# Handover of the conv result to the attention stage: first two batches passed on chip, new token-to-partition layout, shared buffer for the V weights

A Trainium2 kernel in raw Bass, reviewed for correctness before it was run.

## The reference

~~~python
import numpy as np
import jax
import jax.numpy as jnp
def _softmax(x, axis=-1):
    return jax.nn.softmax(x, axis=axis)
def _gelu(x):
    return jax.nn.gelu(x, approximate=True)
def _silu(x):
    return jax.nn.silu(x)
def _sigmoid(x):
    return jax.nn.sigmoid(x)
def _layernorm(x, axis=-1, eps=1e-05):
    m = jnp.mean(x, axis=axis, keepdims=True)
    v = jnp.var(x, axis=axis, keepdims=True)
    return (x - m) / jnp.sqrt(v + eps)
def _scatter_add(tgt, idx, src, axis=0):
    return tgt.at[idx].add(src)
def _segment_sum(src, seg, n):
    return jax.ops.segment_sum(src, seg, n)
kernel_name = 'mk_lm_tower_d1_tok_ids1024_r4_413bc0'
def setup_inputs(seed: int=0):
    np.random.seed(seed)
    _w = jnp.asarray
    def _rec_inputs():
        import jax
        import jax.numpy as jnp
        _rk = jax.random.key(seed)
        x = jax.random.randint(jax.random.fold_in(_rk, 1), (8, 512), 0, 500, jnp.int32)
        return x
    x = _rec_inputs()
    def _L0_tok_setup():
        import jax, jax.numpy as jnp
        import numpy as np
        DIM = 256
        MAX_SEQ_LEN = 500
        KERNEL = 31
        B, N = (32, 500)
        key = jax.random.key(seed)
        k1, k2, k3, k4 = jax.random.split(key, 4)
        x = jax.random.randint(k1, (B, N), 0, MAX_SEQ_LEN)
        embed_table = jax.random.normal(k2, (MAX_SEQ_LEN, DIM), dtype=jnp.float32)
        bound = 1.0 / np.sqrt(KERNEL)
        conv_w = jax.random.uniform(k3, (DIM, 1, KERNEL), minval=-bound, maxval=bound, dtype=jnp.float32)
        conv_b = jax.random.uniform(k4, (DIM,), minval=-bound, maxval=bound, dtype=jnp.float32)
        return {'x': x, 'embed_table': embed_table, 'conv_w': conv_w, 'conv_b': conv_b}
    _L0_tok_all = _L0_tok_setup()
    _L0_tok_in = {k: v for k, v in _L0_tok_all.items() if k in ('embed_table', 'conv_w', 'conv_b')}
    del _L0_tok_all
    def _L0_attn_setup():
        import jax, jax.numpy as jnp
        import numpy as np
        HEADS = 16
        DIM_HEAD = 64
        SCALE = DIM_HEAD ** (-0.5)
        key = jax.random.key(seed)
        k1, k2, k3 = jax.random.split(key, 3)
        B, N, D = (4, 2048, 256)
        inner = HEADS * DIM_HEAD
        x = jax.random.normal(k1, (B, N, D), dtype=jnp.float32)
        w_qkv = jax.random.normal(k2, (D, 3 * inner), dtype=jnp.float32) * D ** (-0.5)
        w_out = jax.random.normal(k3, (inner, D), dtype=jnp.float32) * inner ** (-0.5)
        b_out = jnp.zeros((D,), dtype=jnp.float32)
        return {'x': x, 'w_qkv': w_qkv, 'w_out': w_out, 'b_out': b_out}
    _L0_attn_all = _L0_attn_setup()
    _L0_attn_in = {k: v for k, v in _L0_attn_all.items() if k in ('w_qkv', 'w_out', 'b_out')}
    del _L0_attn_all
    def _L0_ffn_setup():
        import jax, jax.numpy as jnp
        import numpy as np
        N_EMBD = 256
        EXPERT_SIZES = [(4, 256), (4, 512)]
        TOP_K = 2
        B, S = (1, 512)
        WIDTHS = []
        for count, size in EXPERT_SIZES:
            WIDTHS += [size] * count
        OFFSETS = np.concatenate([[0], np.cumsum(WIDTHS)]).astype(np.int64)
        E = len(WIDTHS)
        TOTAL_W = int(OFFSETS[-1])
        MAX_W = max(WIDTHS)
        def _stack_experts(w1, w2):
            W1e, W2e = ([], [])
            for e in range(E):
                off, wd = (int(OFFSETS[e]), WIDTHS[e])
                pad = MAX_W - wd
                W1e.append(jnp.pad(w1[:, off:off + wd], ((0, 0), (0, pad))))
                W2e.append(jnp.pad(w2[off:off + wd, :], ((0, pad), (0, 0))))
            return (jnp.stack(W1e), jnp.stack(W2e))
        key = jax.random.key(seed)
        k1, k2, k3, k4 = jax.random.split(key, 4)
        x = jax.random.normal(k1, (B, S, N_EMBD), jnp.float32)
        router_w = jax.random.normal(k2, (E, N_EMBD), jnp.float32) * 0.02
        w1 = jax.random.truncated_normal(k3, -3.0, 3.0, (N_EMBD, TOTAL_W), jnp.float32) * 0.02
        w2 = jax.random.truncated_normal(k4, -3.0, 3.0, (TOTAL_W, N_EMBD), jnp.float32) * 0.02
        return {'x': x, 'router_w': router_w, 'w1': w1, 'w2': w2}
    _L0_ffn_all = _L0_ffn_setup()
    _L0_ffn_in = {k: v for k, v in _L0_ffn_all.items() if k in ('router_w', 'w1', 'w2')}
    del _L0_ffn_all
    return {'x': x, 'L0_tok_embed_table': _L0_tok_in['embed_table'], 'L0_tok_conv_w': _L0_tok_in['conv_w'], 'L0_tok_conv_b': _L0_tok_in['conv_b'], 'L0_attn_w_qkv': _L0_attn_in['w_qkv'], 'L0_attn_w_out': _L0_attn_in['w_out'], 'L0_attn_b_out': _L0_attn_in['b_out'], 'L0_ffn_router_w': _L0_ffn_in['router_w'], 'L0_ffn_w1': _L0_ffn_in['w1'], 'L0_ffn_w2': _L0_ffn_in['w2']}
def reference(x, L0_tok_embed_table, L0_tok_conv_w, L0_tok_conv_b, L0_attn_w_qkv, L0_attn_w_out, L0_attn_b_out, L0_ffn_router_w, L0_ffn_w1, L0_ffn_w2):
    import jax
    import jax.numpy as jnp
    def _L0_tok_ref(x, embed_table, conv_w, conv_b):
        import jax, jax.numpy as jnp
        import numpy as np
        DIM = 256
        MAX_SEQ_LEN = 500
        KERNEL = 31
        B, N = (32, 500)
        y = embed_table[x]
        y = jnp.transpose(y, (0, 2, 1))
        y = jax.lax.conv_general_dilated(y, conv_w, window_strides=(1,), padding='SAME', dimension_numbers=('NCH', 'OIH', 'NCH'), feature_group_count=DIM)
        y = y + conv_b[None, :, None]
        return jnp.transpose(y, (0, 2, 1))
    def _L0_attn_ref(x, w_qkv, w_out, b_out):
        import jax, jax.numpy as jnp
        import numpy as np
        HEADS = 16
        DIM_HEAD = 64
        SCALE = DIM_HEAD ** (-0.5)
        B, N, D = x.shape
        h, d = (HEADS, DIM_HEAD)
        qkv = x @ w_qkv
        q, k, v = jnp.split(qkv, 3, axis=-1)
        def to_heads(t):
            return t.reshape(B, N, h, d).transpose(0, 2, 1, 3).reshape(B * h, N, d)
        q, k, v = map(to_heads, (q, k, v))
        q = jax.nn.softmax(q * SCALE, axis=-1)
        k = jax.nn.softmax(k, axis=-2)
        context = jnp.einsum('bnd,bne->bde', q, k)
        out = jnp.einsum('bde,bnd->bne', context, v)
        out = out.reshape(B, h, N, d).transpose(0, 2, 1, 3).reshape(B, N, h * d)
        return out @ w_out + b_out
    def _L0_ffn_ref(x, router_w, w1, w2):
        import jax, jax.numpy as jnp
        import numpy as np
        N_EMBD = 256
        EXPERT_SIZES = [(4, 256), (4, 512)]
        TOP_K = 2
        B, S = (1, 512)
        WIDTHS = []
        for count, size in EXPERT_SIZES:
            WIDTHS += [size] * count
        OFFSETS = np.concatenate([[0], np.cumsum(WIDTHS)]).astype(np.int64)
        E = len(WIDTHS)
        TOTAL_W = int(OFFSETS[-1])
        MAX_W = max(WIDTHS)
        def _stack_experts(w1, w2):
            W1e, W2e = ([], [])
            for e in range(E):
                off, wd = (int(OFFSETS[e]), WIDTHS[e])
                pad = MAX_W - wd
                W1e.append(jnp.pad(w1[:, off:off + wd], ((0, 0), (0, pad))))
                W2e.append(jnp.pad(w2[off:off + wd, :], ((0, pad), (0, 0))))
            return (jnp.stack(W1e), jnp.stack(W2e))
        b, s, d = x.shape
        xf = x.reshape(-1, d)
        logits = xf @ router_w.T
        probs = jax.nn.sigmoid(logits.astype(jnp.float32))
        topw, sel = jax.lax.top_k(probs, TOP_K)
        topw = topw / (topw.sum(-1, keepdims=True) + 1e-20)
        topw = topw.astype(x.dtype)
        onehot = sel[:, :, None] == jnp.arange(E)[None, None, :]
        combine = jnp.sum(topw[:, :, None] * onehot, axis=1)
        W1e, W2e = _stack_experts(w1, w2)
        h = jnp.einsum('td,edw->tew', xf, W1e)
        h = jnp.square(jax.nn.relu(h))
        y = jnp.einsum('tew,ewd->ted', h, W2e)
        out = jnp.einsum('ted,te->td', y, combine)
        return out.reshape(b, s, d)
    h = _L0_tok_ref(x, L0_tok_embed_table, L0_tok_conv_w, L0_tok_conv_b)
    h = h + _L0_attn_ref(_layernorm(h, axis=-1), L0_attn_w_qkv, L0_attn_w_out, L0_attn_b_out)
    h = h + _L0_ffn_ref(_layernorm(h, axis=-1), L0_ffn_router_w, L0_ffn_w1, L0_ffn_w2)
    return h
_drawn_inputs = setup_inputs
def setup_inputs(seed=0):
    import zlib
    import numpy as np
    out = dict(_drawn_inputs(seed))
    spreads = {'L0_attn_b_out': (0.0, 0.1)}
    factors = {}
    for name, (base, spread) in spreads.items():
        noise = np.random.default_rng([zlib.crc32(name.encode()), seed]).standard_normal(out[name].shape)
        drawn = base * np.exp(spread * noise) if base else spread * noise
        out[name] = jnp.asarray(drawn.astype(out[name].dtype))
    for name, factor in factors.items():
        out[name] = (out[name] * factor).astype(out[name].dtype)
    return out
~~~

## The kernel before

This version passed the check below.

Parts that the change does not touch are left out, as marked.

~~~python
from contextlib import ExitStack
import concourse.bass as bass
from concourse import mybir
F32 = mybir.dt.float32
F32R = mybir.dt.float32r
BF16 = mybir.dt.bfloat16
I32 = mybir.dt.int32
U32 = mybir.dt.uint32
ALU = mybir.AluOpType
ACT = mybir.ActivationFunctionType
AX = mybir.AxisListType.X
P = 128
BATCHES, SEQ, DIM = 8, 512, 256
TOKENS = BATCHES * SEQ
TAPS = 31
PAD = TAPS // 2
HEADS, DH = 16, 64
INNER = HEADS * DH
SCALE = DH ** -0.5
EPS = 1e-5
BLK = 32
CG = P // BLK
NBLK = SEQ // BLK
GROUPS = DIM // CG
SETS = GROUPS // 4
WIN = 2 * BLK
PITCH = 64
KC = DIM // P
TT = SEQ // P
PAIRS = INNER // P
COLS = P // TT
EXPERTS = 8
NARROW_W, MAXW = 256, 512
WIDTHS = [NARROW_W] * 4 + [MAXW] * 4
NARROW = sum(w == NARROW_W for w in WIDTHS)
FC = MAXW // P
TOPK = 2
QROWS = TOKENS + P
FILLER_ROW = EXPERTS * QROWS
ROW = DIM + 2
TILES = 72
AHEAD = 2
TABLE = TILES + AHEAD
SLOTS = 8
TOTAL_W = sum(WIDTHS)
class Batch:
    def __init__(self, n, par, half):
        self.n, self.par, self.half = n, par, half
    def nth(self, per, k):
        return self.n * per + k
    def is_first(self, count):
        return isinstance(self.n, int) and self.n < count
class Dispatch:
    def __init__(self, sbuf, sem):
# ... lines 55 to 70 left out
def unless_none(fn):
    def part(b, *args):
        if b is not None:
            fn(b, *args)
    return part
def on_all(vector):
    return vector.partition_broadcast(P)
def tower(nc, x, embeddings, conv_w, conv_b, w_qkv, w_out, b_out, router_w, w1, w2, out):
    top = ExitStack()
    with top:
        bank = [top.enter_context(nc.psum_tensor(f"bank{i}", [P, 512], F32)) for i in range(8)]
        def sem(name):
            return top.enter_context(nc.semaphore(name))
        def sbuf(stack, name, shape, dt=F32):
            return stack.enter_context(nc.sbuf_tensor(name, shape, dt))
        taps_d = nc.dram_tensor("taps_d", [DIM + 1, PITCH], F32).ap()
        h_d = nc.dram_tensor("h_d", [TOKENS, DIM], F32).ap()
        queue_d = nc.dram_tensor("queue_d", [FILLER_ROW + P, ROW], F32).ap()
        ident = sbuf(top, "ident", [P, P])
        base = sbuf(top, "base", [P, EXPERTS])
        base0 = sbuf(top, "base0", [P, EXPERTS])
        store = sbuf(top, "store", [P, 3, TOTAL_W])
        table = Dispatch(lambda *args: sbuf(top, *args), sem)
        w1_first = sbuf(top, "w1_first", [P, 2, EXPERTS * MAXW], F32R)
        wqk_hi, wqk_lo = (w1_first[:, n].rearrange("p (k n) -> p k n", k=KC) for n in range(2))
        with ExitStack() as early:
            second_half = sbuf(early, "second_half", [P, 2 * EXPERTS * MAXW])[:]
        w1_second = sbuf(top, "w1_second", [P, 2, EXPERTS * MAXW], F32R)
        w1_parts = (w1_first, w1_second)
        w1_hi_ready, w1_lo_ready, w1_zero = (sem(n) for n in ("w1_hi_ready", "w1_lo_ready", "w1_zero"))
        h_stored = [sem(f"h_stored{n}") for n in range(3)]
        raw_in = [sem(f"raw_in{n}") for n in range(4)]
        with ExitStack() as attn_ctx:
            wv_t = sbuf(attn_ctx, "wv_t", [P, PAIRS, DIM])
            wo = sbuf(attn_ctx, "wo", [P, PAIRS, DIM])
            bo_all = sbuf(attn_ctx, "bo_all", [P, DIM])
            with ExitStack() as conv_ctx:
                convolve(nc, conv_ctx, sem, bank, ident, x, embeddings, conv_w, conv_b, w_qkv, w_out, b_out,
                         taps_d, h_d, store, h_stored, second_half, wqk_hi, wqk_lo, wv_t, wo, bo_all)
            with ExitStack() as ctx:
                attend(nc, ctx, sem, bank, ident, base, base0, router_w, w1, w2, h_d, store, h_stored, raw_in,
                       table, queue_d, out, second_half, wqk_hi, wqk_lo, wv_t, wo, bo_all,
                       w1_parts, w1_hi_ready, w1_lo_ready, w1_zero)
        with ExitStack() as ctx:
            experts(nc, ctx, sem, bank, ident, store, raw_in, table, queue_d, out, w1_parts, w1_lo_ready, w1_zero)
def convolve(nc, ctx, sem, bank, ident, x, embeddings, conv_w, conv_b, w_qkv, w_out, b_out,
             taps_d, h_d, store, h_stored, second_half, wqk_hi, wqk_lo, wv_t, wo, bo_all):
    def sbuf(name, shape, dt=F32):
        return ctx.enter_context(nc.sbuf_tensor(name, shape, dt))
    ids = sbuf("ids", [P, BLK], I32)
    rows = second_half.rearrange("p (i c) -> p i c", c=DIM)
    turned = sbuf("turned", [P, 4, 4, NBLK + 1, BATCHES])
    taps = sbuf("taps", [P, KC, TAPS])
    padded = sbuf("padded", [P, KC, PITCH])
    zeros = sbuf("zeros", [1, PITCH])
    windows = sbuf("windows", [P, GROUPS, WIN])
    banded = sbuf("banded", [P, 2, 16, CG, WIN])
    same_ch = sbuf("same_ch", [P, CG])
    head_rows = sbuf("head_rows", [P, 1])
    tail_rows = sbuf("tail_rows", [P, 1])
    cb_all = sbuf("cb_all", [P, DIM])
    h = store[:].rearrange("p a n -> p (a n)")[:, 0:BLK * DIM].rearrange("p (o c) -> p o c", c=DIM)
    wqk = sbuf("wqk", [P, KC, 2 * INNER])
    wv = sbuf("wv", [P, KC, INNER])
    ids_in, taps_in, bias_in, wqk_in, wv_in, wo_in = (sem(n) for n in (
        "ids_in", "taps_in", "bias_in", "wqk_in", "wv_in", "wo_in"))
    taps_out, gathered, zeros_ready = (sem(n) for n in ("taps_out", "gathered", "zeros_ready"))
    windows_in = [sem(f"windows_in{q}") for q in range(4)]
    padded_zero, padded_ready, ident_zero, ident_ready, masks_ready = (sem(n) for n in (
        "padded_zero", "padded_ready", "ident_zero", "ident_ready", "masks_ready"))
    rows_turned, turned_ready, banded_ready, conv_done, conv_added = (sem(n) for n in (
        "rows_turned", "turned_ready", "banded_ready", "conv_done", "conv_added"))
    wqk_hi_ready, wqk_lo_ready, wv_turned, wv_copied = (sem(n) for n in (
        "wqk_hi_ready", "wqk_lo_ready", "wv_turned", "wv_copied"))
    def load_windows(eng, q):
        width = 16 * PITCH
        src = bass.AP(taps_d.tensor, 16 * q * PITCH, [[1, BLK], [GROUPS * PITCH, CG], [1, width]])
        eng.dma_start(windows[:, 16 * q:16 * q + 16, :].rearrange("p g w -> p (g w)"), src
                      ).then_inc(windows_in[q], 16)
    with nc.Block() as block:
        @block.sync
        def _(sp):
            sp.dma_start(ids[:], x).then_inc(ids_in, 16)
            sp.dma_start(taps[:], conv_w.rearrange("(p a) o k -> p a (o k)", a=KC)).then_inc(taps_in, 16)
            sp.wait_ge(zeros_ready, 1)
            sp.dma_start(taps_d[DIM:DIM + 1, :], zeros[:]).then_inc(taps_out, 16)
            sp.wait_ge(padded_ready, 1)
            sp.dma_start(taps_d[0:DIM, :].rearrange("(p a) j -> p a j", a=KC), padded[:]).then_inc(taps_out, 16)
            sp.wait_ge(taps_out, 32)
            load_windows(sp, 0)
            load_windows(sp, 1)
            sp.dma_start(wv[:], w_qkv.rearrange("(k p) n -> p k n", p=P)[:, :, 2 * INNER:3 * INNER]
                         ).then_inc(wv_in, 16)
            sp.dma_start(cb_all[:], on_all(conv_b)).then_inc(bias_in, 16)
            sp.wait_ge(gathered, 16 * BLK)
            sp.dma_start(wqk[:], w_qkv.rearrange("(k p) n -> p k n", p=P)[:, :, 0:2 * INNER]).then_inc(wqk_in, 16)
            sp.dma_start(wo[:], w_out.rearrange("(a p) n -> p a n", p=P)).then_inc(wo_in, 16)
            sp.dma_start(bo_all[:], on_all(b_out)).then_inc(wo_in, 16)
            sp.wait_ge(wo_in, 32)
            sp.wait_ge(conv_added, SETS)
            for b in range(2):
                store_h(sp, h_d, store, b).then_inc(h_stored[b], 16)
        @block.gpsimd
        def _(pool):
            nc.gpsimd.memset(ident[:], 0.0).then_inc(ident_zero, 1)
            pool.wait_ge(ident_zero, 1)
            nc.gpsimd.affine_select(out=ident[:], in_=ident[:], compare_op=ALU.not_equal, fill=1.0, base=0,
                                    pattern=[[-1, P]], channel_multiplier=1).then_inc(ident_ready, 1)
            pool.wait_ge(ids_in, 16)
            for i in range(BLK):
                pool.indirect_dma_start(out=rows[:, BLK - 1 - i, :], out_offset=None, in_=embeddings,
                                        in_offset=bass.IndirectOffsetOnAxis(ap=ids[:, i:i + 1].bitcast(U32), axis=0)
                                        ).then_inc(gathered, 16)
            for k in range(KC):
                pool.wait_ge(wqk_hi_ready, k + 1)
                nc.gpsimd.tensor_tensor(wqk_lo[:, k], wqk[:, k], wqk_hi[:, k].bitcast(F32), ALU.subtract
                                        ).then_inc(wqk_lo_ready, 1)
        @block.scalar
        def _(act):
# ... lines 190 to 204 left out
            for k in range(KC):
                nc.scalar.activation(wqk_hi[:, k], wqk[:, k], ACT.Copy).then_inc(wqk_hi_ready, 1)
            make_banded(2)
            make_banded(3)
        @block.vector
        def _(dve):
# ... lines 211 to 215 left out
            dve.wait_ge(ident_ready, 1)
            nc.vector.tensor_reduce(same_ch[:], ident[:].rearrange("p (i c) -> p c i", c=CG), AX, ALU.add
                                    ).then_inc(masks_ready, 1)
            nc.vector.tensor_reduce(tail_rows[:], ident[:, P - CG * PAD:P], AX, ALU.add).then_inc(masks_ready, 1)
            nc.vector.tensor_reduce(head_rows[:], ident[:, 0:P - CG * PAD], AX, ALU.add).then_inc(masks_ready, 1)
            dve.wait_ge(masks_ready, 3)
            def take_turned(s):
                dve.wait_ge(rows_turned, s + 1)
                src = bank[s % 4][:].rearrange("p (g s b) -> p g s b", g=4, s=NBLK)
                dst = turned[:, s % 4]
                nc.vector.tensor_copy(dst[:, :, 1:NBLK], src[:, :, 1:NBLK])
# ... lines 227 to 229 left out
            def add_bias(s):
                dve.wait_ge(conv_done, s + 1)
                if s == 0:
                    dve.wait_ge(bias_in, 16)
                src = bank[4 + s % 4][:].rearrange("p (g c o) -> p g c o", g=4, c=CG)
                dst = h[:].rearrange("p o (c g) -> p g c o", c=CG)[:, 4 * s:4 * s + 4]
                bias = cb_all[:].rearrange("p (c g) -> p g c", c=CG)[:, 4 * s:4 * s + 4].unsqueeze(3
                    ).to_broadcast([P, 4, CG, BLK])
                nc.vector.tensor_tensor(dst, src, bias, ALU.add).then_inc(conv_added, 1)
            for n in range(4):
                dve.wait_ge(wv_turned, n + 1)
                nc.vector.tensor_copy(wv_t[:, 2 * n:2 * n + 2, :],
                                      bank[n][:].rearrange("p (a k) -> p a k", a=2)).then_inc(wv_copied, 1)
            take_turned(0)
            take_turned(1)
# ... lines 245 to 249 left out
        def _(pe):
            def turn(s):
                if s >= 4:
                    pe.wait_ge(turned_ready, s - 3)
                else:
                    pe.wait_ge(wv_copied, s + 1)
                for g in range(4):
                    last = nc.tensor.transpose(bank[s % 4][:, P * g:P * g + P],
                                               rows.rearrange("p i (c g) -> p g (i c)", c=CG)[:, 4 * s + g],
                                               ident[:])
                last.then_inc(rows_turned, 1)
            def conv(s):
# ... lines 262 to 265 left out
                for g in range(4):
                    o = bank[4 + s % 4][:, P * g:P * g + P]
                    cols = turned[:, s % 4, g].rearrange("p s b -> p (s b)")
                    m = banded[:, (s // 4) % 2, 4 * (s % 4) + g]
                    nc.tensor.matmul(o, cols[:, 0:P], m[:, :, BLK:WIN], start=True, stop=False)
                    last = nc.tensor.matmul(o, cols[:, BATCHES:BATCHES + P], m[:, :, 0:BLK],
                                            start=False, stop=True)
                last.then_inc(conv_done, 1)
            pe.wait_ge(ident_ready, 1)
            pe.wait_ge(wv_in, 16)
            for n in range(4):
                for a in range(2):
                    for k in range(KC):
                        last = nc.tensor.transpose(bank[n][:, 256 * a + P * k:256 * a + P * k + P],
                                                   wv[:, k, P * (2 * n + a):P * (2 * n + a) + P], ident[:])
                last.then_inc(wv_turned, 1)
            pe.wait_ge(gathered, 16 * BLK)
            turn(0)
            turn(1)
            for s in range(SETS):
                if s + 2 < SETS:
                    turn(s + 2)
                conv(s)
def raw_piece(weights, n):
    w1, w2 = weights
    if n < KC:
        return w1.rearrange("(k p) n -> k p n", p=P)[n]
    return w2.rearrange("(h c p) n -> h p c n", p=P, h=2)[n - KC]
def raw_place(store, n):
    return store[:, n % 3] if n < KC else store[:, n % 3].rearrange("p (c n) -> p c n", n=DIM)
def store_h(sp, h_d, store, b):
    rows = store[b::BATCHES].rearrange("p a n -> p (a n)")[:, 0:BLK * DIM]
    return sp.dma_start(h_d.rearrange("(b s o) c -> s b (o c)", b=BATCHES, o=BLK)[:, b], rows)
def piece(store, n, dst):
    r = store[:, n % 3]
    if n < KC:
        own = NARROW * NARROW_W
        return [(r[:, 0:own].rearrange("p (e w) -> p e w", w=NARROW_W),
                 dst[:, 0:NARROW * MAXW].rearrange("p (e w) -> p e w", w=MAXW)[:, :, 0:NARROW_W]),
                (r[:, own:], dst[:, NARROW * MAXW:])]
    r = r.rearrange("p (c n) -> p c n", n=DIM)
    if n == KC:
        return [(r[:, 0:8].rearrange("p (e c) n -> p e (c n)", c=2),
                 dst[:, 0:NARROW * FC].rearrange("p (e c) n -> p e (c n)", c=FC)[:, :, 0:2 * DIM]),
                (r[:, 8:12], dst[:, NARROW * FC:NARROW * FC + 4])]
    return [(r, dst[:, NARROW * FC + 4:])]
def attend(nc, ctx, sem, bank, ident, base, base0, router_w, w1, w2, h_d, store, h_stored, raw_in,
           table, queue_d, out, second_half, wqk_hi, wqk_lo, wv_t, wo, bo_all,
           w1_parts, w1_hi_ready, w1_lo_ready, w1_zero):
    def sbuf(name, shape, dt=F32):
        return ctx.enter_context(nc.sbuf_tensor(name, shape, dt))
    h_in = sbuf("h_in", [P, 2, TT, DIM])
    res = sbuf("res", [P, 2, TT, DIM])
    xn = sbuf("xn", [P, TT, DIM])
    xt_hi = sbuf("xt_hi", [P, 2, KC, SEQ], F32R)
    xt_lo = sbuf("xt_lo", [P, 2, KC, SEQ], F32R)
    q = second_half.rearrange("p (b t n) -> p b t n", b=2, t=TT)
    q_max = sbuf("q_max", [P, 2, 8])
    q_sum = sbuf("q_sum", [P, 2, 8])
    q_inv = sbuf("q_inv", [P, 2, 2 * TT, 8])
    k_negmax = sbuf("k_negmax", [P, PAIRS])
    k_exps = sbuf("k_exps", [P, 2, SEQ])
    k_sum = sbuf("k_sum", [P, 2, PAIRS])
    k_inv = sbuf("k_inv", [P, PAIRS])
    k = sbuf("k", [P, TT, INNER])
    context = sbuf("context", [P, PAIRS, P])
    g = sbuf("g", [P, PAIRS, DIM])
# ... lines 333 to 342 left out
    rstd2 = sbuf("rstd2", [P, TT])
    x2_t = sbuf("x2_t", [P, KC, SEQ])
    logits_t = x2_t[:, 0, 0:P]
    row = sbuf("row", [P, TT, TOPK, ROW])
# ... lines 347 to 351 left out
    best_atf = sbuf("best_atf", [P, TOPK, TT])
    top_sum = sbuf("top_sum", [P, TT])
    which = sbuf("which", [P, TOPK * TT, EXPERTS])
    counted = sbuf("counted", [P, TT * EXPERTS], BF16)
    place = sbuf("place", [P, TT, EXPERTS])
    placed = sbuf("placed", [P, TOPK * TT, EXPERTS])
    slotf = sbuf("slotf", [P, TOPK * TT])
    slot = sbuf("slot", [P, TOPK * TT], U32)
    before = sbuf("before", [P, P], BF16)
    every = sbuf("every", [P, P], BF16)
    expert_no = sbuf("expert_no", [P, EXPERTS])
    token_no = sbuf("token_no", [P, TT])
    loaded = [sem(f"loaded{i}") for i in range(2)]
    stored = [sem(f"stored{i}") for i in range(2)]
    consts_pool, rw_in, rw_turned, rw_copied = (
        sem(n) for n in ("consts_pool", "rw_in", "rw_turned", "rw_copied"))
    ln_chain, stats_ready, var_ready, rstd_ready, xn_ready = (
        sem(n) for n in ("ln_chain", "stats_ready", "var_ready", "rstd_ready", "xn_ready"))
    res_ready, qk_psum, xt_hi_ready, xt_lo_ready, q_chain = (
        sem(n) for n in ("res_ready", "qk_psum", "xt_hi_ready", "xt_lo_ready", "q_chain"))
    q_shifted, q_exp_ready, q_inv_ready, q_ready, k_max_ready = (
        sem(n) for n in ("q_shifted", "q_exp_ready", "q_inv_ready", "q_ready", "k_max_ready"))
    k_exp_ready, k_psum, k_ready, tail_chain, tail_psum = (
        sem(n) for n in ("k_exp_ready", "k_psum", "k_ready", "tail_chain", "tail_psum"))
    ctx_ready, g_ready, m_hi_ready, m_lo_ready, res_added = (
# ... lines 377 to 383 left out
    QK_USES, Q_UNITS, TAIL_USES = 2 + 2 * TT + PAIRS, 2 * TT, 12
    LN_LINKS, Q_LINKS, TAIL_LINKS, BEST_LINKS, ROUTE_LINKS = 1, 2 * Q_UNITS, 2, 6, 15
    def qk_bank(use):
        return bank[use % 3]
    def k_bank(c):
        return bank[3 + c % 2]
    def tail_bank(use):
        return bank[5 + use % 3]
    def steps(engine, step):
        b = [Batch(n, n % 2, n // 2) for n in range(BATCHES)]
        step(None, None, b[0], None)
        step(b[0], None, b[1], None)
        step(b[1], b[0], b[2], None)
        with engine.Fori(1, BATCHES // 2) as i:
            even, odd = Batch(i * 2, 0, i), Batch(i * 2 + 1, 1, i)
            step(even, Batch(i * 2 - 1, 1, i - 1), odd, Batch(i * 2 - 2, 0, i - 1))
            step(odd, even, Batch(i * 2 + 2, 0, i + 1), Batch(i * 2 - 1, 1, i - 1))
        step(None, b[BATCHES - 1], None, b[BATCHES - 2])
        step(None, None, None, b[BATCHES - 1])
    with nc.Block() as block:
        @block.sync
        def _(sp):
            sp.dma_start(rw, router_w).then_inc(rw_in, 16)
            @unless_none
            def load(b):
                if not (b.is_first(2)):
                    sp.wait_ge(xn_ready, b.nth(1, -1))
                    sp.wait_ge(res_ready, b.nth(1, -1))
                if b.is_first(3):
                    sp.wait_ge(h_stored[b.n], 16 if b.n < 2 else 16 * (BATCHES - 2))
                first = b.n * SEQ if isinstance(b.n, int) else (b.n % BATCHES) * SEQ
                sp.dma_start(h_in[:, b.par], h_d[bass.ds(first, SEQ), :].rearrange("(t p) c -> p t c", p=P)
                             ).then_inc(loaded[b.par], 16)
                if b.is_first(2) and b.n == 1:
                    for later in range(2, BATCHES):
                        store_h(sp, h_d, store, later).then_inc(h_stored[2], 16)
                if b.is_first(3) and b.n == 2:
                    for n in range(3):
                        sp.dma_start(raw_place(store, n), raw_piece((w1, w2), n)).then_inc(raw_in[n], 16)
            @unless_none
            def store_h2(b):
                sp.wait_ge(res_added, b.nth(2, 2))
                sp.dma_start(out[bass.ds(b.n * SEQ, SEQ), :].rearrange("(t p) c -> p t c", p=P), res[:, b.par]
                             ).then_inc(stored[b.par], 16)
            def step(b, prev, nxt, old):
                load(nxt)
                store_h2(prev)
            steps(sp, step)
            sp.wait_ge(w1_lo_ready, 1)
            sp.dma_start(raw_place(store, 3), raw_piece((w1, w2), 3)).then_inc(raw_in[3], 16)
            sp.wait_ge(table.filler_ready, 1)
            sp.dma_start(out[TOKENS:TOKENS + P, :], table.filler[:, 0:DIM]).then_inc(table.filled, 16)
            sp.dma_start(queue_d[FILLER_ROW:FILLER_ROW + P, :], table.filler[:]).then_inc(table.filled, 16)
            sp.wait_ge(table.ends_ready, 1)
            for e in range(EXPERTS):
                at = sp.value_load(table.end_i[0:1, e:e + 1], min_val=0, max_val=FILLER_ROW)
                sp.dma_start(queue_d[bass.ds(at, P), :], table.filler[:]).then_inc(table.filled, 16)
            for s in stored:
                sp.wait_ge(s, 16 * BATCHES // 2)
        @block.gpsimd
        def _(pool):
            nc.gpsimd.memset(minus_half[:], -0.5).then_inc(consts_pool, 1)
            nc.gpsimd.memset(before[:], 1.0).then_inc(consts_pool, 1)
            nc.gpsimd.memset(every[:], 1.0).then_inc(consts_pool, 1)
            nc.gpsimd.memset(context[:], 0.0).then_inc(consts_pool, 1)
            nc.gpsimd.iota(expert_no[:], [[1, EXPERTS]], base=0, channel_multiplier=0,
                           allow_small_or_imprecise_dtypes=True).then_inc(consts_pool, 1)
            nc.gpsimd.iota(base0[:], [[QROWS, EXPERTS]], base=0, channel_multiplier=0,
                           allow_small_or_imprecise_dtypes=True).then_inc(consts_pool, 1)
            nc.gpsimd.iota(base[:], [[QROWS, EXPERTS]], base=0, channel_multiplier=0,
                           allow_small_or_imprecise_dtypes=True).then_inc(consts_pool, 1)
            nc.gpsimd.iota(token_no[:], [[P, TT]], base=0, channel_multiplier=1,
                           allow_small_or_imprecise_dtypes=True).then_inc(consts_pool, 1)
            nc.gpsimd.memset(table.filler[:], 0.0).then_inc(table.consts, 1)
            nc.gpsimd.memset(table.upto[:], 1.0).then_inc(table.consts, 1)
            nc.gpsimd.iota(table.tile_no[:], [[1, TABLE]], base=0, channel_multiplier=0,
                           allow_small_or_imprecise_dtypes=True).then_inc(table.consts, 1)
            pool.wait_ge(table.consts, 3)
            nc.gpsimd.affine_select(out=table.upto[:], in_=table.upto[:], compare_op=ALU.is_ge, fill=0.0, base=0,
                                    pattern=[[1, EXPERTS], [-1, EXPERTS]], channel_multiplier=0
                                    ).then_inc(table.consts, 1)
            nc.gpsimd.iota(table.filler[:].bitcast(I32)[:, DIM + 1:ROW], [[1, 1]], base=TOKENS, channel_multiplier=1
                           ).then_inc(table.filler_ready, 1)
            pool.wait_ge(consts_pool, 8)
            nc.gpsimd.affine_select(out=before[:], in_=before[:], compare_op=ALU.is_gt, fill=0.0, base=0,
                                    pattern=[[1, P]], channel_multiplier=-1).then_inc(consts_pool, 1)
            @unless_none
            def residual(b):
                pool.wait_ge(loaded[b.par], (b.half + 1) * 16)
                if not (b.is_first(2)):
                    pool.wait_ge(stored[b.par], b.half * 16)
                    pool.wait_ge(row_ready, b.nth(1, -1))
                nc.gpsimd.tensor_tensor(res[:, b.par], h_in[:, b.par],
                                        bo_all[:].unsqueeze(1).to_broadcast([P, TT, DIM]), ALU.add
                                        ).then_inc(res_ready, 1)
            def root(b, mv, ve, r, ready, mid, done):
                wait_apart(pool, ready, b.nth(1, 1), pool_passed)
                nc.gpsimd.tensor_scalar(ve[:], mv[:, :, 1], EPS, None, ALU.add).then_inc(mid, 1)
                pool.wait_ge(mid, b.nth(1, 1))
                nc.gpsimd.tensor_tensor(r[:], ve[:], minus_half[:], ALU.pow).then_inc(done, 1)
            @unless_none
            def root1(b):
                root(b, mean_var, var_eps, rstd, stats_ready, var_ready, rstd_ready)
            @unless_none
            def root2(b):
                root(b, mean_var2, var_eps2, rstd2, stats2_ready, var2_ready, rstd2_ready)
            @unless_none
            def q_norm(b, u):
                pool.wait_ge(q_inv_ready, b.nth(Q_UNITS, u + 1))
                v = q[:, b.par, u // 2, 512 * (u % 2):512 * (u % 2) + 512].rearrange("p (h d) -> p h d", d=DH)
                nc.gpsimd.tensor_tensor(v, v, q_inv[:, b.par, u].unsqueeze(2).to_broadcast([P, 8, DH]), ALU.mult
                                        ).then_inc(q_ready, 1)
            @unless_none
            def enqueue(b):
                wait_apart(pool, slots_ready, b.nth(1, 1), pool_passed)
                for c in range(TOPK):
                    for t in range(TT):
                        pool.indirect_dma_start(
                            out=queue_d, in_=row[:, t, c, :], in_offset=None,
                            out_offset=bass.IndirectOffsetOnAxis(ap=slot[:, TT * c + t:TT * c + t + 1], axis=0)
                        ).then_inc(queued, 16)
            @unless_none
            def w1_pads(last):
                pool.wait_ge(qk_psum, BATCHES * QK_USES)
                pool.wait_ge(tail_psum, last.nth(TAIL_USES, 2))
                for kk in range(KC):
                    for part in range(2):
                        pad = w1_parts[kk][:, part].bitcast(F32)[:, 0:NARROW * MAXW]
                        nc.gpsimd.memset(pad.rearrange("p (e w) -> p e w", w=MAXW)[:, :, NARROW_W:MAXW], 0.0
                                         ).then_inc(w1_zero, 1)
            def step(b, prev, nxt, old):
# ... lines 515 to 527 left out
                residual(nxt)
            steps(pool, step)
            pool.wait_ge(queued, 16 * TOPK * TT * BATCHES)
        @block.scalar
        def _(act):
# ... lines 533 to 545 left out
            def k_exp(b, c):
# ... lines 547 to 549 left out
                nc.scalar.activation(k_exps[:, c % 2], qk_bank(10 + c)[:], ACT.Exp, bias=k_negmax[:, c:c + 1],
                                     accum_out=k_sum[:, b.par, c:c + 1]).then_inc(k_exp_ready, 1)
            @unless_none
            def k_take(b, c):
# ... lines 554 to 575 left out
            def w1_high(last, kk):
                act.wait_ge(raw_in[kk], 16)
                act.wait_ge(qk_psum, BATCHES * QK_USES)
                act.wait_ge(tail_psum, last.nth(TAIL_USES, 2))
                for src, dst in piece(store, kk, w1_parts[kk][:, 0]):
# ... lines 581 to 623 left out
        def _(dve):
# ... lines 625 to 637 left out
            def ln_stats(b):
                dve.wait_ge(loaded[b.par], (b.half + 1) * 16)
                for t in range(TT):
                    last = nc.vector.bn_stats(stats[:, t], h_in[:, b.par, t])
# ... lines 642 to 646 left out
            def ln_apply(b):
# ... lines 648 to 650 left out
                for t in range(TT):
                    last = nc.vector.tensor_scalar(xn[:, t], h_in[:, b.par, t], mean_var[:, t, 0:1], rstd[:, t:t + 1],
                                                   ALU.subtract, ALU.mult)
                last.then_inc(xn_ready, 1)
            @unless_none
            def xt_low(b, kk):
# ... lines 657 to 669 left out
            def q_total(b, u):
                dve.wait_ge(q_exp_ready, b.nth(Q_UNITS, u + 1))
                v = q[:, b.par, u // 2, 512 * (u % 2):512 * (u % 2) + 512].rearrange("p (h d) -> p h d", d=DH)
                link(nc.vector.tensor_reduce(q_sum[:, u % 2], v, AX, ALU.add), q_chain, b, Q_LINKS,
                     min(2 * u + 3, Q_LINKS))
                nc.vector.reciprocal(q_inv[:, b.par, u], q_sum[:, u % 2]).then_inc(q_inv_ready, 1)
            @unless_none
            def k_max(b, c):
# ... lines 678 to 701 left out
            def add_attention(b):
                dve.wait_ge(res_ready, b.nth(1, 1))
                for n in range(2):
                    dve.wait_ge(tail_psum, b.nth(TAIL_USES, 8 + n))
# ... lines 706 to 830 left out
            space, at = x2_t[:].rearrange("p k n -> p (k n)"), [0]
            def taken(rows, n):
                at[0] += n
                return space[0:rows, at[0] - n:at[0]]
# ... lines 835 to 869 left out
        def _(pe):
# ... lines 871 to 876 left out
            pe.wait_ge(consts_pool, 9)
            def first(b):
                return b.is_first(1)
            def qk_free(b, use):
# ... lines 881 to 891 left out
            TAIL_READS = [(ctx_ready, 2, 1), (ctx_ready, 2, 2), (g_ready, 4, 1), (g_ready, 4, 2),
                          (g_ready, 4, 3), (g_ready, 4, 4), (m_lo_ready, 1, 1), (res_added, 2, 1),
                          (res_added, 2, 2), (x2t_ready, 2, 1), (x2t_ready, 2, 2), (slots_ready, 1, 1)]
            def tail_free(b, use):
# ... lines 896 to 898 left out
                done, per, n = TAIL_READS[prev % TAIL_USES]
                pe.wait_ge(done, b.nth(per, n if prev >= 0 else n - per))
            @unless_none
            def xt(b, kk):
                pe.wait_ge(xn_ready, b.nth(1, 1))
                qk_free(b, kk)
                for t in range(TT):
# ... lines 906 to 1005 left out
            def router_turn(b):
                pe.wait_ge(logits_ready, b.nth(1, 1))
                nc.tensor.transpose(tail_bank(11)[:, 0:P], logits_t, ident[:]).then_inc(tail_psum, 1)
            @unless_none
            def ranks(b):
# ... lines 1011 to 1058 left out
def experts(nc, ctx, sem, bank, ident, store, raw_in, table, queue_d, out, w1_parts, w1_lo_ready, w1_zero):
    def sbuf(name, shape, dt=F32):
        return ctx.enter_context(nc.sbuf_tensor(name, shape, dt))
# ... lines 1062 to 1095 left out
    with nc.Block() as block:
        @block.sync
        def _(sp):
            sp.wait_ge(table.ready, 1)
            sp.wait_ge(table.filled, 16 * (EXPERTS + 2))
            def load(j, u, turn):
                at = sp.value_load(table.row_of[0:1, bass.ds(j, 1)], min_val=0, max_val=FILLER_ROW)
                if turn is not None:
                    sp.wait_ge(added[u % 2], (turn * (SLOTS // 2) + u // 2 + 1) * 16)
                sp.dma_start(rows[:, u], queue_d[bass.ds(at, P), :]).then_inc(rows_in[u], 16)
            for j in range(SLOTS):
                load(j, j, None)
# ... lines 1108 to 1112 left out
        @block.gpsimd
        def _(pool):
            for a in (act_w[:], a_hi[:].bitcast(F32), a_lo[:].bitcast(F32)):
                nc.gpsimd.memset(a[:, :, NARROW_W:MAXW], 0.0).then_inc(halves_zero, 1)
            for w in (w2_hi, w2_lo):
                pad = w[:].bitcast(F32)[:, 0:NARROW * FC].rearrange("p (e c) n -> p e (c n)", c=FC)
                nc.gpsimd.memset(pad[:, :, 2 * DIM:], 0.0).then_inc(pads_zero, 1)
            def add(j, u, pair):
                wait_apart(pool, y_ready, j + 1, pool_passed3)
                if not isinstance(j, int) or j >= 2:
                    wait_apart(pool, added[u % 2], pair * 16, pool_passed3)
                if isinstance(j, int) and 1 <= j <= 2:
                    wait_apart(pool, added[1 - u % 2], 16, pool_passed3)
                elif not isinstance(j, int) or j > 2:
                    differs16 = pool.value_load(table.apart[0:1, bass.ds(j, 1)], min_val=0, max_val=16)
                    wait_apart(pool, added[1 - u % 2], (pair + u % 2 - 1) * 16 + differs16, pool_passed3)
                pool.indirect_dma_start(
                    out=out, in_=y[:, u % 2, :], in_offset=None, compute_op=ALU.add,
                    out_offset=bass.IndirectOffsetOnAxis(ap=rows[:, u, DIM + 1:ROW].bitcast(U32), axis=0)
                ).then_inc(added[u % 2], 16)
            pool.wait_ge(table.ready, 1)
            for j in range(SLOTS):
                add(j, j, j // 2)
# ... lines 1136 to 1138 left out
            for s in added:
                pool.wait_ge(s, 16 * TILES // 2)
        @block.scalar
        def _(act):
            def w2_high(n):
                act.wait_ge(raw_in[n], 16)
                for src, dst in piece(store, n, w2_hi):
                    last = nc.scalar.activation(dst, src, ACT.Copy)
                last.then_inc(w2_hi_ready, 1)
            def x_high(j, u):
                need(act, x_turned, j + 1)
                need(act, up_done, j - 1)
                nc.scalar.activation(x_hi[:, u % 2], bank[u % 2][:, 0:DIM], ACT.Copy).then_inc(x_hi_ready, 1)
            def take_relu(j, u, width):
                need(act, up_done, j + 1)
# ... lines 1154 to 1161 left out
            def take_y(j, u, pair):
                need(act, down_done, j + 1)
                need(act, added[u % 2], pair * 16)
                nc.scalar.activation(y[:, u % 2], bank[6 + u % 2][:, 0:DIM], ACT.Copy).then_inc(y_ready, 1)
            def step(turn, u, width):
                j, pair = turn * SLOTS + u, turn * (SLOTS // 2) + u // 2
# ... lines 1168 to 1284 left out
_INS = ['x', 'L0_tok_embed_table', 'L0_tok_conv_w', 'L0_tok_conv_b', 'L0_attn_w_qkv', 'L0_attn_w_out',
        'L0_attn_b_out', 'L0_ffn_router_w', 'L0_ffn_w1', 'L0_ffn_w2']
def kernel(**inputs):
# ... lines 1288 to 1292 left out
    for name in _INS:
# ... lines 1294 to 1298 left out
        args.append(nc.dram_tensor(f"in_{name}", a.shape, mybir.dt.from_np(a.dtype), kind="ExternalInput").ap())
    out = nc.dram_tensor("out", (TOKENS + P, DIM), F32, kind="ExternalOutput").ap()
# ... lines 1301 to 1304 left out
~~~

## The change

The conv output of batches 0 and 1 no longer goes through DRAM before attention starts. It is copied straight from `store` into `h_in`, which now lives across both stages and serves as the buffer for `wv` while the conv runs. To make that copy contiguous, token `p * TT + t` of a batch now sits on partition `p`, slot `t`, and the loads, the output stores and `token_no` follow this layout. Only batches 2 to 7 are still written to `h_d`, under one `h_stored` semaphore, and the first residual waits for the first layernorm.

~~~diff
--- before.py
+++ after.py
@@ -97,25 +97,27 @@
             second_half = sbuf(early, "second_half", [P, 2 * EXPERTS * MAXW])[:]
         w1_second = sbuf(top, "w1_second", [P, 2, EXPERTS * MAXW], F32R)
         w1_parts = (w1_first, w1_second)
         w1_hi_ready, w1_lo_ready, w1_zero = (sem(n) for n in ("w1_hi_ready", "w1_lo_ready", "w1_zero"))
-        h_stored = [sem(f"h_stored{n}") for n in range(3)]
+        h_stored = sem("h_stored")
+        loaded = [sem(f"loaded{i}") for i in range(2)]
         raw_in = [sem(f"raw_in{n}") for n in range(4)]
         with ExitStack() as attn_ctx:
             wv_t = sbuf(attn_ctx, "wv_t", [P, PAIRS, DIM])
             wo = sbuf(attn_ctx, "wo", [P, PAIRS, DIM])
             bo_all = sbuf(attn_ctx, "bo_all", [P, DIM])
+            h_in = sbuf(attn_ctx, "h_in", [P, 2, TT, DIM])
             with ExitStack() as conv_ctx:
                 convolve(nc, conv_ctx, sem, bank, ident, x, embeddings, conv_w, conv_b, w_qkv, w_out, b_out,
-                         taps_d, h_d, store, h_stored, second_half, wqk_hi, wqk_lo, wv_t, wo, bo_all)
+                         taps_d, store, h_in, loaded, second_half, wqk_hi, wqk_lo, wv_t, wo, bo_all)
             with ExitStack() as ctx:
-                attend(nc, ctx, sem, bank, ident, base, base0, router_w, w1, w2, h_d, store, h_stored, raw_in,
+                attend(nc, ctx, sem, bank, ident, base, base0, router_w, w1, w2, h_d, store, h_in, loaded, h_stored, raw_in,
                        table, queue_d, out, second_half, wqk_hi, wqk_lo, wv_t, wo, bo_all,
                        w1_parts, w1_hi_ready, w1_lo_ready, w1_zero)
         with ExitStack() as ctx:
             experts(nc, ctx, sem, bank, ident, store, raw_in, table, queue_d, out, w1_parts, w1_lo_ready, w1_zero)
 def convolve(nc, ctx, sem, bank, ident, x, embeddings, conv_w, conv_b, w_qkv, w_out, b_out,
-             taps_d, h_d, store, h_stored, second_half, wqk_hi, wqk_lo, wv_t, wo, bo_all):
+             taps_d, store, h_in, loaded, second_half, wqk_hi, wqk_lo, wv_t, wo, bo_all):
     def sbuf(name, shape, dt=F32):
         return ctx.enter_context(nc.sbuf_tensor(name, shape, dt))
     ids = sbuf("ids", [P, BLK], I32)
     rows = second_half.rearrange("p (i c) -> p i c", c=DIM)
@@ -130,9 +132,9 @@
     tail_rows = sbuf("tail_rows", [P, 1])
     cb_all = sbuf("cb_all", [P, DIM])
     h = store[:].rearrange("p a n -> p (a n)")[:, 0:BLK * DIM].rearrange("p (o c) -> p o c", c=DIM)
     wqk = sbuf("wqk", [P, KC, 2 * INNER])
-    wv = sbuf("wv", [P, KC, INNER])
+    wv = h_in[:].rearrange("p b t c -> p (b t c)").rearrange("p (k n) -> p k n", k=KC)
     ids_in, taps_in, bias_in, wqk_in, wv_in, wo_in = (sem(n) for n in (
         "ids_in", "taps_in", "bias_in", "wqk_in", "wv_in", "wo_in"))
     taps_out, gathered, zeros_ready = (sem(n) for n in ("taps_out", "gathered", "zeros_ready"))
     windows_in = [sem(f"windows_in{q}") for q in range(4)]
@@ -158,9 +160,9 @@
             sp.dma_start(taps_d[0:DIM, :].rearrange("(p a) j -> p a j", a=KC), padded[:]).then_inc(taps_out, 16)
             sp.wait_ge(taps_out, 32)
             load_windows(sp, 0)
             load_windows(sp, 1)
-            sp.dma_start(wv[:], w_qkv.rearrange("(k p) n -> p k n", p=P)[:, :, 2 * INNER:3 * INNER]
+            sp.dma_start(wv, w_qkv.rearrange("(k p) n -> p k n", p=P)[:, :, 2 * INNER:3 * INNER]
                          ).then_inc(wv_in, 16)
             sp.dma_start(cb_all[:], on_all(conv_b)).then_inc(bias_in, 16)
             sp.wait_ge(gathered, 16 * BLK)
             sp.dma_start(wqk[:], w_qkv.rearrange("(k p) n -> p k n", p=P)[:, :, 0:2 * INNER]).then_inc(wqk_in, 16)
@@ -168,9 +170,10 @@
             sp.dma_start(bo_all[:], on_all(b_out)).then_inc(wo_in, 16)
             sp.wait_ge(wo_in, 32)
             sp.wait_ge(conv_added, SETS)
             for b in range(2):
-                store_h(sp, h_d, store, b).then_inc(h_stored[b], 16)
+                sp.dma_start(h_in[:, b], stored_h(store, b).rearrange("s (i t c) -> s i t c", t=TT, c=DIM)
+                             ).then_inc(loaded[b], 16)
         @block.gpsimd
         def _(pool):
             nc.gpsimd.memset(ident[:], 0.0).then_inc(ident_zero, 1)
             pool.wait_ge(ident_zero, 1)
@@ -292,11 +295,12 @@
         return w1.rearrange("(k p) n -> k p n", p=P)[n]
     return w2.rearrange("(h c p) n -> h p c n", p=P, h=2)[n - KC]
 def raw_place(store, n):
     return store[:, n % 3] if n < KC else store[:, n % 3].rearrange("p (c n) -> p c n", n=DIM)
+def stored_h(store, b):
+    return store[b::BATCHES].rearrange("p a n -> p (a n)")[:, 0:BLK * DIM]
 def store_h(sp, h_d, store, b):
-    rows = store[b::BATCHES].rearrange("p a n -> p (a n)")[:, 0:BLK * DIM]
-    return sp.dma_start(h_d.rearrange("(b s o) c -> s b (o c)", b=BATCHES, o=BLK)[:, b], rows)
+    return sp.dma_start(h_d.rearrange("(b s o) c -> s b (o c)", b=BATCHES, o=BLK)[:, b], stored_h(store, b))
 def piece(store, n, dst):
     r = store[:, n % 3]
     if n < KC:
         own = NARROW * NARROW_W
@@ -308,14 +312,13 @@
         return [(r[:, 0:8].rearrange("p (e c) n -> p e (c n)", c=2),
                  dst[:, 0:NARROW * FC].rearrange("p (e c) n -> p e (c n)", c=FC)[:, :, 0:2 * DIM]),
                 (r[:, 8:12], dst[:, NARROW * FC:NARROW * FC + 4])]
     return [(r, dst[:, NARROW * FC + 4:])]
-def attend(nc, ctx, sem, bank, ident, base, base0, router_w, w1, w2, h_d, store, h_stored, raw_in,
+def attend(nc, ctx, sem, bank, ident, base, base0, router_w, w1, w2, h_d, store, h_in, loaded, h_stored, raw_in,
            table, queue_d, out, second_half, wqk_hi, wqk_lo, wv_t, wo, bo_all,
            w1_parts, w1_hi_ready, w1_lo_ready, w1_zero):
     def sbuf(name, shape, dt=F32):
         return ctx.enter_context(nc.sbuf_tensor(name, shape, dt))
-    h_in = sbuf("h_in", [P, 2, TT, DIM])
     res = sbuf("res", [P, 2, TT, DIM])
     xn = sbuf("xn", [P, TT, DIM])
     xt_hi = sbuf("xt_hi", [P, 2, KC, SEQ], F32R)
     xt_lo = sbuf("xt_lo", [P, 2, KC, SEQ], F32R)
@@ -360,9 +363,8 @@
     before = sbuf("before", [P, P], BF16)
     every = sbuf("every", [P, P], BF16)
     expert_no = sbuf("expert_no", [P, EXPERTS])
     token_no = sbuf("token_no", [P, TT])
-    loaded = [sem(f"loaded{i}") for i in range(2)]
     stored = [sem(f"stored{i}") for i in range(2)]
     consts_pool, rw_in, rw_turned, rw_copied = (
         sem(n) for n in ("consts_pool", "rw_in", "rw_turned", "rw_copied"))
     ln_chain, stats_ready, var_ready, rstd_ready, xn_ready = (
@@ -405,26 +407,29 @@
         def _(sp):
             sp.dma_start(rw, router_w).then_inc(rw_in, 16)
             @unless_none
             def load(b):
-                if not (b.is_first(2)):
-                    sp.wait_ge(xn_ready, b.nth(1, -1))
-                    sp.wait_ge(res_ready, b.nth(1, -1))
+                if b.is_first(2):
+                    if b.n == 1:
+                        for later in range(2, BATCHES):
+                            store_h(sp, h_d, store, later).then_inc(h_stored, 16)
+                    return
+                sp.wait_ge(xn_ready, b.nth(1, -1))
+                sp.wait_ge(res_ready, b.nth(1, -1))
                 if b.is_first(3):
-                    sp.wait_ge(h_stored[b.n], 16 if b.n < 2 else 16 * (BATCHES - 2))
+                    sp.wait_ge(h_stored, 16 * (BATCHES - 2))
+                    for par in range(2):
+                        sp.wait_ge(loaded[par], 16)
                 first = b.n * SEQ if isinstance(b.n, int) else (b.n % BATCHES) * SEQ
-                sp.dma_start(h_in[:, b.par], h_d[bass.ds(first, SEQ), :].rearrange("(t p) c -> p t c", p=P)
+                sp.dma_start(h_in[:, b.par], h_d[bass.ds(first, SEQ), :].rearrange("(p t) c -> p t c", t=TT)
                              ).then_inc(loaded[b.par], 16)
-                if b.is_first(2) and b.n == 1:
-                    for later in range(2, BATCHES):
-                        store_h(sp, h_d, store, later).then_inc(h_stored[2], 16)
                 if b.is_first(3) and b.n == 2:
                     for n in range(3):
                         sp.dma_start(raw_place(store, n), raw_piece((w1, w2), n)).then_inc(raw_in[n], 16)
             @unless_none
             def store_h2(b):
                 sp.wait_ge(res_added, b.nth(2, 2))
-                sp.dma_start(out[bass.ds(b.n * SEQ, SEQ), :].rearrange("(t p) c -> p t c", p=P), res[:, b.par]
+                sp.dma_start(out[bass.ds(b.n * SEQ, SEQ), :].rearrange("(p t) c -> p t c", t=TT), res[:, b.par]
                              ).then_inc(stored[b.par], 16)
             def step(b, prev, nxt, old):
                 load(nxt)
                 store_h2(prev)
@@ -451,9 +456,9 @@
             nc.gpsimd.iota(base0[:], [[QROWS, EXPERTS]], base=0, channel_multiplier=0,
                            allow_small_or_imprecise_dtypes=True).then_inc(consts_pool, 1)
             nc.gpsimd.iota(base[:], [[QROWS, EXPERTS]], base=0, channel_multiplier=0,
                            allow_small_or_imprecise_dtypes=True).then_inc(consts_pool, 1)
-            nc.gpsimd.iota(token_no[:], [[P, TT]], base=0, channel_multiplier=1,
+            nc.gpsimd.iota(token_no[:], [[1, TT]], base=0, channel_multiplier=TT,
                            allow_small_or_imprecise_dtypes=True).then_inc(consts_pool, 1)
             nc.gpsimd.memset(table.filler[:], 0.0).then_inc(table.consts, 1)
             nc.gpsimd.memset(table.upto[:], 1.0).then_inc(table.consts, 1)
             nc.gpsimd.iota(table.tile_no[:], [[1, TABLE]], base=0, channel_multiplier=0,
@@ -472,8 +477,10 @@
                 pool.wait_ge(loaded[b.par], (b.half + 1) * 16)
                 if not (b.is_first(2)):
                     pool.wait_ge(stored[b.par], b.half * 16)
                     pool.wait_ge(row_ready, b.nth(1, -1))
+                elif b.n == 0:
+                    pool.wait_ge(xn_ready, 1)
                 nc.gpsimd.tensor_tensor(res[:, b.par], h_in[:, b.par],
                                         bo_all[:].unsqueeze(1).to_broadcast([P, TT, DIM]), ALU.add
                                         ).then_inc(res_ready, 1)
             def root(b, mv, ve, r, ready, mid, done):
~~~

## The check

The check is the build for the chip, then a run in the instruction-level simulator with its race detector on. The run must end, and the outputs must be finite and agree with the reference within bounds. The ways it can end:

A. it passes
B. a data race: two accesses to the same memory (SBUF, PSUM or DRAM) that nothing orders, a PSUM bank conflict among them
C. a semaphore race: a wait that different increments can meet, or an increment or clear that is not ordered with a wait and can change what the wait sees
D. deadlock or hang: instructions wait on each other for ever, whether the build finds the cycle, the simulator stops, or the run times out
E. NaN or inf turns up in an output or on the way
F. wrong values: finite, but they differ from the reference by more than the check allows
G. a read of memory that was never written or still holds another tile's data, or an access out of bounds
H. the build refuses the kernel: no space, an operand or instruction that the hardware rules do not allow, or a check of the builder such as low-precision accumulation
I. the chip stops the program with an error

## The review, before the run

**Layout.** Partition `s*8+b` of `store` holds 32 tokens of batch `b`. With `"s (i t c) -> s i t c"`, `i` has 8 values, so the source order (s, i, t, c) matches `h_in[:, b]` with p = 8s+i and token 4p+t. Element counts agree: 16·8192 = 128·1024. The two sides differ in rank, but `load_windows` already copies [32, 4, 1024] into [128, 1024]. Only dim 0 steps partitions on either side.

The load, the output store and the iota (`[[1, TT]]`, `channel_multiplier=TT`) all use 4p+t. Attention and routing do not depend on token order within a batch. Safe.

**`wv` inside `h_in`.** Both hold 2048 floats per partition. The last readers are the PE transposes. DVE waits for `wv_turned` up to 4 before its `conv_added` increments, and SP waits for `conv_added` at `SETS` before overwriting. Ordered. SBUF use is unchanged, since 8 KiB merely moves between scopes.

**`store` reuse.** The raw weight loads at n == 2 follow waits for `h_stored` at 96 and both `loaded` semaphores at 16. All eight readers of `store` are therefore finished. Safe.

**`loaded` counts.** Parity 0 is raised by convolve and by loads 2, 4, 6 and 8, which gives 80. The highest wait is batch 8, half 4, also 80. Parity 1 gets 64 for batches 1, 3, 5 and 7. The load of batch 2 cannot raise `loaded[0]` early, because it waits for `xn_ready` and `res_ready` at 1, after both consumers passed their waits for 16. Safe.

**New `pool.wait_ge(xn_ready, 1)`.** It needs `root1` of batch 0 to come earlier on Pool. `residual(nxt)` is the last call of `step`, and the parity-buffered `xt_hi` points to layernorm running on `nxt`. A cycle is unlikely.

**`h_d` coverage.** This is the place that deserves the least trust. The only remaining writer is `for later in range(2, BATCHES): store_h(...)`. It fills rows 1024 to 4095, so rows 0 to 1023 are never written.

The readers go past batch 7. In `steps`, the loop runs i = 1, 2, 3, and its second call passes `Batch(i * 2 + 2, 0, i + 1)` as `nxt`, which gives 4, 6 and 8. The load of batch 8 is not skipped: `is_first(2)` is false for a loop value, and `unless_none` lets it through.

Its address is `(b.n % BATCHES) * SEQ`, which is 8 % 8 = 0, so it reads `h_d[0:512]`. Before the change, convolve stored batch 0 there, so this surplus prefetch got finite data. Now it reads DRAM that nothing wrote, and the simulator holds NaN there.

The NaNs land in `h_in[:, 0]`. `residual(nxt)` computes `res` from them, and the layernorm of `nxt` would take them through `bn_stats`, the `pow` on Pool and `xn`. Batch 8 is never stored: the closing steps pass None as `nxt` and handle only batches 7 and 6. The final output would therefore probably be right, but a simulator that checks values on the way meets NaN at this DMA or at its first consumer. Keeping the store of batch 0, or wrapping to a written batch, would close it.

**Which letter.** The root is a read of never-written DRAM. Such memory is filled with NaN, so the visible failure is most likely a non-finite value on the way. A report worded as an uninitialised read is the main alternative. It passes only if nothing looks at the discarded batch.

**Numerics.** The arithmetic for the eight real batches is unchanged, except for the order in which the sums over tokens are taken.

Chances: A 9%, B 4%, C 2%, D 3%, E 48%, F 2%, G 27%, H 4%, I 1%.

Forecast: E.

## The result

The version produced NaN or inf.

~~~text
NonfiniteError: h_d has 131072 nan elements, 100%
~~~

## The repair

A later version passed the same check. Against the failing version:

~~~diff
--- before.py
+++ after.py
@@ -404,25 +404,25 @@
         step(None, None, None, b[BATCHES - 1])
     with nc.Block() as block:
         @block.sync
         def _(sp):
             sp.dma_start(rw, router_w).then_inc(rw_in, 16)
             @unless_none
             def load(b):
                 if b.is_first(2):
                     if b.n == 1:
-                        for later in range(2, BATCHES):
+                        for later in [*range(2, BATCHES), 0]:
                             store_h(sp, h_d, store, later).then_inc(h_stored, 16)
                     return
                 sp.wait_ge(xn_ready, b.nth(1, -1))
                 sp.wait_ge(res_ready, b.nth(1, -1))
                 if b.is_first(3):
-                    sp.wait_ge(h_stored, 16 * (BATCHES - 2))
+                    sp.wait_ge(h_stored, 16 * (BATCHES - 1))
                     for par in range(2):
                         sp.wait_ge(loaded[par], 16)
                 first = b.n * SEQ if isinstance(b.n, int) else (b.n % BATCHES) * SEQ
                 sp.dma_start(h_in[:, b.par], h_d[bass.ds(first, SEQ), :].rearrange("(p t) c -> p t c", t=TT)
                              ).then_inc(loaded[b.par], 16)
                 if b.is_first(3) and b.n == 2:
                     for n in range(3):
                         sp.dma_start(raw_place(store, n), raw_piece((w1, w2), n)).then_inc(raw_in[n], 16)
             @unless_none
~~~

## Which parts matter

Each of these was run through the same check:

- only the part of the repair at lines 413 to 413 (from `for later in range(2, BATCHES):`) of the failing version: failed with a semaphore race ("SemaphoreRace: SP (I-631) waits for semaphore $109 h_stored >= 96, which can be met by SP (I-620) (incremented it to 16), SP (I-621) (incremented it to 32), SP (I-622) (incremented it to 48), SP (I-623) (incremented it to 64), SP (I-624) (incremented it to 80), SP (I-625) (incremented it to 96) and also by SP (I-621) (incremented it to 32), SP (I-622) (incremented it to 48), SP (I-623) (incremented it to 64), SP (I-624) (incremented it to 80), SP (I-625) (incremented it to 96), SP (I-626) (incremented it to 112): on hardware the wait may pass after eithe")
- only the part of the repair at lines 419 to 419 (from `sp.wait_ge(h_stored, 16 * (BATCHES - 2))`) of the failing version: deadlocked ("DeadlockException: Deadlock detected! / simulate(): machine quiescent with 9 timeline(s) still parked — deadlock: /   core 0 I-1230: parked on SemWait { wait: SyncWait { sync_type: semaphore, id: 163, ant_name: Some("k_max_ready"), wait_mode: sem_ge_imm, wait_value: Some(10), wait_reg: None }, receive_overhead_ns: 4 }")

## Why

**The fault.** The change removed the only write to rows of `h_d` that a later load still reads. Before it, `convolve` stored batches 0 and 1 into `h_d`. After it, those two batches go straight to `h_in`, and the one remaining writer is `for later in range(2, BATCHES):` around `store_h(sp, h_d, store, later)`. That fills rows 2·512 = 1024 to 4095 and leaves rows 0 to 1023 unwritten.

**The reader.** In `load`, batches 0 and 1 now return early, and batch 2 comes from the unrolled `step(b[1], b[0], b[2], None)`. `Fori(1, BATCHES // 2)` runs i = 1, 2, 3. Its first call loads `odd`, which is 3, 5, 7. Its second loads `Batch(i * 2 + 2, 0, i + 1)`, which is 4, 6, 8.

Batch 8 does not exist. `is_first` is false for a loop value, so nothing skips it. Its start is `(b.n % BATCHES) * SEQ` = 0, so the DMA reads `h_d[0:512]`.

The arithmetic matches the message: 512 rows of 256 floats are 131072 elements, and all of them are unwritten, hence "131072 nan elements, 100%". Before the change the same surplus prefetch read the stored batch 0.

**The repair.** Two lines work together.

- Line 413, `for later in [*range(2, BATCHES), 0]:`, stores batch 0 again. This gives the surplus load written bytes and is what removes the NaN.
- Line 419 raises the wait to `16 * (BATCHES - 1)` = 112, because seven stores now increment `h_stored`. It stands before the load of batch 2 in SP order, so the store of batch 0 has landed long before the load of batch 8. It also holds back the raw weight loads that overwrite `store`.

Neither part passes alone.

- With line 413 only, seven stores can reach 112 while the wait asks for 96. The message shows two sets of increments that can meet it: I-620 to I-625, or I-621 to I-626. The wait no longer says which stores have landed.
- With line 419 only, the six stores can give at most 96. They come earlier in SP's code, in `load` of batch 1, and the wait for 112 comes later, in `load` of batch 2. No increment remains, so SP never issues the load of batch 2 or anything after it. The printed waiter, I-1230 on `k_max_ready`, is one of nine parked timelines. It is consistent with starvation downstream, but the chain to it runs through lines left out.

The repair cures the uninitialised read. It does not remove the surplus load of batch 8, whose result the printed code does not store. Rows 512 to 1023 stay unwritten, but no printed load reads them.

The token layout, `wv` inside `h_in`, the `token_no` iota, the moved `loaded` semaphores and the new `pool.wait_ge(xn_ready, 1)` are unchanged by the repair, and the repaired version passed with them.

**Not settled.** Wrapping the load of batch 8 to a written batch may be another way out (not run). Skipping that load alone would not do: `residual(nxt)` of batch 8 waits for `loaded[0]` at (4 + 1)·16 = 80, which is reached only with that load's increment, so its consumers would have to be skipped too. The message names no instruction. The tie to the load of batch 8 rests on the count above and on there being no other load of rows 0 to 1023 in the printed code.

## On a chip

Probably no wrong output: the printed closing steps pass None as `nxt` and store only up to batch 7, so whatever bytes DRAM held in those rows would enter only a discarded batch. This rests on the code, some of whose consumers are left out, and no chip run is shown; the NaN itself comes from the simulator's filling of unwritten memory.

## The review in hindsight

The forecast was E and the cause was the right one. The deciding step was to expand `Fori` for i = 3, reach batch 8, apply `% BATCHES`, and compare row 0 with the rows that `range(2, BATCHES)` still writes. The review also allowed that the check might fire at the DMA itself, and the message, which names `h_d`, fits that.

There is one real flaw, in the cure. "Keeping the store of batch 0, or wrapping to a written batch, would close it" leaves out the semaphore. If that store goes on `h_stored`, as in the repair, there are seven increments of 16 against `sp.wait_ge(h_stored, 16 * (BATCHES - 2))`. The run with the store line alone failed with a semaphore race. The review had counted the 96 itself, so the need for 112 was within reach.

## What to carry to other kernels

When a change stops writing part of a DRAM buffer, list every remaining reader with its real index, including prefetches past the last trip and addresses wrapped by a modulo. A load whose result is thrown away still needs written source bytes to pass this check.

When a DMA is added to or taken from a semaphore ahead of its wait, change the wait in the same edit. Here the store alone gave a semaphore race and the higher count alone gave a deadlock.
